# A change to a kernel

A Trainium2 kernel in raw Bass. Each change is traced through the code before it is run; then its result is given, and at the end why.

## The inputs

The reference program's inputs, by name, type and shape:

~~~text
L0_attn_x: float32 [1, 4096, 256]
L0_attn_Wq: float32 [256, 256]
L0_attn_bq: float32 [256]
L0_attn_Wk: float32 [256, 256]
L0_attn_bk: float32 [256]
L0_attn_Wv: float32 [256, 256]
L0_attn_bv: float32 [256]
L0_attn_Wo: float32 [256, 256]
L0_attn_bo: float32 [256]
L0_attn_dp_w1: float32 [256, 128]
L0_attn_dp_b1: float32 [128]
L0_attn_ln_g: float32 [128]
L0_attn_ln_b: float32 [128]
L0_attn_dp_w2: float32 [128, 1]
L0_attn_dp_b2: float32 [1]
L0_attn_g_w1: float32 [1, 16]
L0_attn_g_b1: float32 [16]
L0_attn_g_w2: float32 [16, 1]
L0_attn_g_b2: float32 [1]
L0_ffn_w_shared_in: float32 [256, 512]
L0_ffn_w_shared_out: float32 [256, 256]
L0_ffn_w1_shared: float32 [256, 512]
L0_ffn_w2: float32 [8, 256, 256]
L0_ffn_w_gate: float32 [256, 8]
L0_ffn_gate_bias: float32 [8]
L0_c: float32 [1, 256]
L0_wmod: float32 [256, 1536]
L1_attn_Wq: float32 [256, 256]
L1_attn_Wk: float32 [256, 256]
L1_attn_Wv: float32 [256, 256]
L1_attn_Wb: float32 [256, 4]
L1_attn_Wgamma: float32 [256, 4]
L1_attn_rot_logit: float32 [4]
L1_attn_conv_q: float32 [256, 4]
L1_attn_conv_k: float32 [256, 4]
L1_attn_conv_v: float32 [256, 4]
L1_attn_o_norm_w: float32 [64]
L1_attn_Wo: float32 [256, 256]
L1_attn_frac_conv_w: float32 [4, 256, 2]
L1_attn_frac_gate_w: float32 [256, 1]
L1_attn_frac_gate_b: float32 [1]
L1_attn_mixer_norm_w: float32 [256]
L1_ffn_weight_q: int8 [256, 256]
L1_ffn_weight_scale: float32 [256]
L1_ffn_bias: float32 [256]
L1_c: float32 [1, 256]
L1_wmod: float32 [256, 1536]
~~~

## The kernel

This version passes the check below. Parts that the changes do not touch are left out, as marked.

~~~python
import concourse.bass as bass
from concourse import mybir
from contextlib import ExitStack
F32 = mybir.dt.float32
BF16 = mybir.dt.bfloat16
ACT = mybir.ActivationFunctionType
ALU = mybir.AluOpType
AX = mybir.AxisListType
P = 128
S, E = 4096, 256
T = S // P
G = S // 512
J = 4
EH = E // P
H, DH = 16, 16
HID = 128
GW = 16
LN_EPS = 1e-5
NEG = -1e30
class Steps:
    def __init__(self, *names, back=1):
        self.primed = back * len(names)
        self.at = {n: i + 1 for i, n in enumerate(names)}
        self.n = len(names)
    def __call__(self, turn, name):
        return turn * self.n + self.primed + self.at[name]
def bcast(ap, n):
    return ap.rearrange("(o c) -> o c", o=1).broadcast_to([n, ap.shape[0]])
def setup(nc, k, d, sb, sem):
    ld = sem("loaded_weights")
    n_ld = [0]
    def load(q, dst, src):
        q.dma_start(dst, src, allow_slow_non_contiguous=True).then_inc(ld, 16)
        n_ld[0] += 16
# ... lines 35 to 45 left out
    with ExitStack() as st:
# ... lines 47 to 54 left out
        rows = [(0, 2), (0, 5), (1, 2), (1, 5), (1, 4), (1, 3)]
# ... lines 56 to 71 left out
        def _(dve):
# ... lines 73 to 86 left out
            nc.vector.tensor_scalar(k["cb1"][:], rowp[:, 4, 0:E], 1.0, None, ALU.add)
            nc.vector.tensor_copy(k["sb1"][:], rowp[:, 5, 0:E]).then_inc(v_done, 1)
            dve.wait_ge(v_done, 2)
            for l in (0, 1):
                for w in (1, 4):
                    nc.vector.tensor_scalar(k[f"mod{l}"][:, 2 * w:2 * w + 2], k[f"mod{l}"][:, 2 * w:2 * w + 2],
                                            1.0, None, ALU.add)
# ... lines 94 to 96 left out
            nc.vector.tensor_scalar(tmp[:], tmp[:], -1.0, None, ALU.add).then_inc(v_done, 1)
            dve.wait_ge(v_done, 4)
            for i, name in enumerate(("ga0", "gb0", "ga1", "gb1")):
# ... lines 100 to 102 left out
        def _(pe):
# ... lines 104 to 107 left out
                        nc.tensor.matmul(colp[:, l, m:m + 1], wm[l][:, h, m * P:(m + 1) * P],
                                         k[f"silu{l}"][:, h:h + 1], start=(h == 0), stop=(h == 1))
            for i, (l, w) in enumerate(rows):
                for h in range(EH):
# ... lines 112 to 121 stand in the diff
        def ps(n, s, t=F32):
            return st.enter_context(nc.psum_tensor(f"project_{n}", s, t))
        wqk = sb("wqk", [P, EH, 2, E])
# ... lines 125 to 170 stand in the diff
                cols = bass.ds(g * 512, 512)
                sp.wait_ge(ad, A(g, "hi_3"))
                sp.sem_inc(sheld, 1)
                sp.dma_start(qk_out[0][:, :, cols], hi[:]).then_inc(hi_out, 16)
                sp.wait_ge(ad, A(g, "mid_3"))
                sp.dma_start(qk_out[1][:, :, cols], mid[:]).then_inc(mid_out, 16)
                sp.wait_ge(pd, 4 * g + 8)
                sp.dma_start(qk_out[2][:, :, cols], lo[:]).then_inc(lo_out, 16)
            sp.wait_ge(hi_out, 16 * G + 16)
            sp.wait_ge(mid_out, 16 * G + 16)
            sp.wait_ge(lo_out, 16 * G + 16)
        @block.scalar
        def _(act):
# ... lines 184 to 215 stand in the diff
            nc.gpsimd.memset(v17[:, :, :, DH:DH + 1], 1.0).then_inc(pd, 4)
            with pool.Fori(0, G) as g:
                for m in range(4):
                    pool.wait_ge(ad, A(g, f"mid_{m}"))
                    pool.wait_ge(lo_out, 16 * g + 16)
# ... lines 221 to 259 stand in the diff
                for j in range(J):
                    last = nc.vector.bn_aggr(hmv[:, j, :], hs6[:, j, :])
                last.then_inc(vd, 1)
                dve.wait_ge(ad, A(g, "hstd"))
# ... lines 264 to 325 stand in the diff
    QPARTS = (0, 1, 2, 0, 1, 0)
    BLK = 1024
    NPT = 4
    units = []
# ... lines 330 to 336 left out
    last_of = [max(i for i, u in enumerate(units) if u[0] == s) for s in range(2)]
    pieces = [(i, c, min(512, P * (i + 1) - 512 * c)) for i in range(T) for c in range(i // 4 + 1)]
# ... lines 339 to 343 left out
    NB = 3
    TURNS = H // NB
    with ExitStack() as st:
        def sb(n, s, t=F32):
            return st.enter_context(nc.sbuf_tensor(f"attn_{n}", s, t))
        def ps(n, s, t=F32):
            return st.enter_context(nc.psum_tensor(f"attn_{n}", s, t))
        KX = [sb(f"KX{b}", [P, S], BF16) for b in range(NB)]
        QX = [sb(f"QX{b}", [P, S], BF16) for b in range(NB)]
        VH = [sb(f"VH{b}", [P, T, DH + 1]) for b in range(NB)]
# ... lines 354 to 356 left out
        pm = sb("pm", [P, T, 8]); nm = sb("nm", [P, T])
        nmT = sb("nmT", [32, P]); rT = sb("rT", [32, P])
        parts = sb("parts", [32, 3, P], BF16)
        ES = [ps(f"ES{b}", [P, BLK]) for b in range(2)]
        MS = [ps(f"MS{b}", [P, 512]) for b in range(3)]
        OP = ps("OP", [P, 512])
        held = sem("pool_held")
        mask_in, ready = sem("mask_in"), sem("attn_ready")
        loaded = [sem(f"qk_loaded{b}") for b in range(NB)]
        max_scores, max_taken, negmax = sem("max_scores"), sem("max_taken"), sem("negmax")
        split, v_copied, max_rows = sem("max_split"), sem("v_copied"), sem("max_rows")
        exp_scores, exp_done, pv_done = sem("exp_scores"), sem("exp_done"), sem("pv_done")
        o_evac, o_out = sem("o_evac"), [sem(f"o_out{s}") for s in range(2)]
        sheld = sem("attn_sp_held")
        block = st.enter_context(nc.Block())
# ... lines 372 to 377 stand in the diff
                                 qk_dram[KPARTS[r]][bass.ds(E + h * DH, DH), :]).then_inc(loaded[b], 16)
                    sp.dma_start(QX[b][DH * r:DH * r + DH, :],
                                 qk_dram[QPARTS[r]][bass.ds(h * DH, DH), :]).then_inc(loaded[b], 16)
            def store(h, s):
                sp.wait_ge(o_evac, 2 * h + s + 3)
                sp.sem_inc(sheld, 1)
                for j in range(4):
                    sp.dma_start(ot_dram[bass.ds(h * (DH + 1), DH + 1), 2048 * s + 512 * j:2048 * s + 512 * j + 512],
                                 OS[s][32 * j:32 * j + DH + 1, :]).then_inc(o_out[s], 16)
            def turn(h, b, more):
                store(h, 0)
                if more:
                    sp.wait_ge(exp_scores, NE * h + NE)
                    sp.sem_inc(sheld, 1)
                    load(h + NB, b)
                store(h, 1)
            for s in range(2):
# ... lines 395 to 402 stand in the diff
            for h in range(H - 1 - NB, H):
                turn(h, h % NB, h + NB < H)
            for s in range(2):
                sp.wait_ge(o_out[s], 64 * H + 64 + 64 * s)
        @block.gpsimd
        def _(pool):
            for b in range(NB):
                nc.gpsimd.memset(KX[b][ROWS:MAXR, :], 1.0).then_inc(ready, 1)
            def split_max(h, b):
                pool.wait_ge(pv_done, NE * h + NE)
                nc.gpsimd.tensor_copy(VH[b][:].rearrange("p t (o c) -> p t o c", o=1),
                                      v17[:, :, bass.ds(h, 1), :]).then_inc(v_copied, 1)
                pool.wait_ge(max_taken, NM * h + NM)
                pool.sem_inc(held, 1)
                nc.gpsimd.tensor_scalar(parts[:, 0, :], nmT[:], 1.0, None, ALU.mult).then_inc(split, 1)
                pool.wait_ge(split, 4 * h + 5)
                nc.gpsimd.tensor_tensor(rT[:], nmT[:], parts[:, 0, :], ALU.subtract).then_inc(split, 1)
                pool.wait_ge(split, 4 * h + 6)
                pool.sem_inc(held, 1)
                nc.gpsimd.tensor_scalar(parts[:, 1, :], rT[:], 1.0, None, ALU.mult).then_inc(split, 1)
                pool.wait_ge(split, 4 * h + 7)
                nc.gpsimd.tensor_tensor(parts[:, 2, :], rT[:], parts[:, 1, :], ALU.subtract).then_inc(split, 1)
                pool.wait_ge(split, 4 * h + 8)
                pool.sem_inc(held, 1)
# ... lines 427 to 432 stand in the diff
                    split_max(NB * i + b, b)
            split_max(H - 1, (H - 1) % NB)
        @block.scalar
        def _(act):
            def take_out(e, pv_count, out_count):
# ... lines 438 to 443 stand in the diff
                    w = q1 - q0
                    act.wait_ge(exp_scores, NE * h + u + 1)
                    act.wait_ge(pv_done, NE * h + u - NPT + 1 + 3 * NE)
                    nc.scalar.activation(PT[u % NPT][:, BLK - w:], ES[u % 2][:, BLK - w:], ACT.Exp,
                                         scale=DH ** -0.5).then_inc(exp_done, 1)
# ... lines 449 to 452 left out
            take_out(1, NE * H + 3 * NE, 64 * H + 64)
        @block.vector
        def _(dve):
# ... lines 456 to 458 left out
            nc.vector.memset(pm[:], NEG).then_inc(ready, 1)
            with dve.Fori(0, H) as h:
                for n, (i, c, w) in enumerate(pieces):
                    dve.wait_ge(max_scores, NM * h + n + 1)
                    nc.vector.tensor_reduce(pm[:, i, c:c + 1], MS[n % 3][:, 0:w], AX.X, ALU.max).then_inc(max_taken, 1)
                dve.wait_ge(max_taken, NM * h + NM - 1)
                nc.vector.tensor_reduce(nm[:], pm[:], AX.X, ALU.max, negate=True).then_inc(negmax, 1)
                dve.wait_ge(max_scores, NM * h + NM)
                dve.wait_ge(split, 4 * h + 4)
                nc.vector.tensor_copy(nmT[:], MS[(NM - 1) % 3][0:T, 0:P]).then_inc(max_taken, 1)
        @block.tensor
        def _(pe):
            def max_piece(h, b, n):
# ... lines 472 to 476 left out
                if n == NM - 1:
                    pe.wait_ge(negmax, h + 1)
                    nc.tensor.transpose(MS[n % 3][0:T, 0:P], nm[:], k["ident"][:]).then_inc(max_scores, 1)
# ... lines 480 to 528 left out
            pe.wait_ge(ready, NB + 1)
# ... lines 530 to 535 left out
            def turn(h, i, b):
                more = b is not None
                b = b or 0
                if more:
                    pe.wait_ge(loaded[(b + 1) % NB], LOADS * (i + 1 + (b + 1) // NB))
                for u in range(NE):
# ... lines 542 to 546 left out
                    elif more:
                        scores(h + 1, (b + 1) % NB, u + 2 - NE)
# ... lines 549 to 552 left out
            with pe.Fori(0, TURNS) as i:
                for b in range(NB):
                    turn(NB * i + b, i, b)
            turn(H - 1, TURNS, None)
NEXP = 8
def layer0_weights(nc, d, sb, sem):
# ... lines 559 to 562 left out
    wl = sem("w3_loaded")
    def issue(sp):
        def w(dst, src):
            sp.dma_start(dst, src).then_inc(wl, 16)
        w(wo[:], d["L0_attn_Wo"].rearrange("(h p) n -> p h n", p=P))
        w(bo[:], d["L0_attn_bo"].rearrange("(o n) -> o n", o=1))
        w(w_in[:, :, 0, :], d["L0_ffn_w_shared_in"].rearrange("(h p) n -> p h n", p=P))
        w(w_in[:, :, 1, :], d["L0_ffn_w1_shared"].rearrange("(h p) n -> p h n", p=P))
        w(w_so[:], d["L0_ffn_w_shared_out"].rearrange("(h p) n -> p h n", p=P))
        for h in range(EH):
            w(w2[:, h, :, :], d["L0_ffn_w2"][:, h * P:(h + 1) * P, :].rearrange("e p n -> p e n"))
        w(wg[:], d["L0_ffn_w_gate"].rearrange("(h p) n -> p h n", p=P))
# ... lines 575 to 581 stand in the diff
    V = Steps("lmax", "lsub", "esum", "erec", "p", "gt", "eq", "eqm", "cnt", "rank", "w", "s_0", "s_1", "s_2", "s_3",
              *[f"acc_{j}_{e}" for j in range(J) for e in range(NEXP + 1)])
    A = Steps("exp", "sg_0", "sg_1", "sg_2", "sg_3")
    M = Steps("lg", "ab_0", "ab_1", "ab_2", "ab_3",
              *[n for j in range(J) for n in (f"sh_{j}", *[f"ex_{j}_{e}" for e in range(NEXP // 2)])])
    with ExitStack() as st:
        def sb(n, s, t=F32):
            return st.enter_context(nc.sbuf_tensor(f"l0out_{n}", s, t))
        def ps(n, s, t=F32):
            return st.enter_context(nc.psum_tensor(f"l0out_{n}", s, t))
        wo, bo, w_in, w_so, w2, wg, bg, lower, wl = weights
        OTg = sb("OTg", [P, EH, 512]); LB = sb("LB", [P, EH, 512])
        st6 = sb("st6", [P, J, 6]); mv = sb("mv", [P, J, 2]); sd = sb("sd", [P, J]); rs = sb("rs", [P, J])
        eps = sb("eps", [P, 1])
        xn = sb("xn", [P, J, E]); hT = sb("hT", [P, EH, 512])
# ... lines 597 to 600 left out
        tp = ps("tp", [P, EH, 512]); ring = ps("ring", [P, 4, 512]); shp = ps("shp", [P, 512]); lgp = ps("lgp", [P, 512])
        scaled, eps_set = sem("w3_scaled"), sem("eps_set")
        ol = sem("attn_loaded")
        vd, ad, md, held = sem("p3_dve"), sem("p3_act"), sem("p3_pe"), sem("p3_held")
        fvd, fad, fmd = sem("p3_front_dve"), sem("p3_front_act"), sem("p3_front_pe")
        sheld = sem("l0out_sp_held")
        block = st.enter_context(nc.Block())
        NWL = 16 * 10
        ot3 = ot_dram.rearrange("(h r) q -> h r q", r=DH + 1)
        @block.sync
        def _(sp):
            def load(g):
                cols = bass.ds(g * 512, 512)
                for h in range(EH):
                    hs = slice(8 * h, 8 * h + 8)
# ... lines 616 to 621 stand in the diff
                load(g)
        @block.gpsimd
        def _(pool):
            nc.gpsimd.memset(eps[:], LN_EPS).then_inc(eps_set, 1)
        @block.scalar
        def _(act):
            act.wait_ge(eps_set, 1)
            def front(g):
                act.wait_ge(fvd, FV(g, "aggr"))
                nc.scalar.activation(sd[:], mv[:, :, 1], ACT.Sqrt, bias=eps[:]).then_inc(fad, 1)
                act.wait_ge(fmd, FM(g, "tp"))
                for h in range(EH):
                    last = nc.scalar.activation(hT[:, h, :], tp[:, h, :], ACT.Identity,
                                                bias=k["mod0"][:, 6 + h:7 + h], scale=k["mod0"][:, 8 + h:9 + h])
                last.then_inc(fad, 1)
            def network(g):
                act.wait_ge(vd, V(g, "lsub"))
                nc.scalar.activation(lx[:], lx[:], ACT.Exp).then_inc(ad, 1)
                for i in range(4):
                    act.wait_ge(md, M(g, f"ab_{i}"))
# ... lines 642 to 645 left out
                    nc.scalar.activation(sg[:, i % 2, :], ring[:, 2 * (i % 2), :], ACT.Silu).then_inc(ad, 1)
            act.sem_inc(ad, A.primed)
# ... lines 648 to 653 left out
        def _(dve):
# ... lines 655 to 665 left out
            def divide(g, part):
                if part < 2:
                    dve.wait_ge(ol, 64 * g + 64)
                    nc.vector.reciprocal(LB[:, part, :], LB[:, part, :]).then_inc(fvd, 1)
                else:
                    dve.wait_ge(fvd, FV(g, "rl_1"))
                    nc.vector.tensor_tensor(OTg[:], OTg[:], LB[:], ALU.mult).then_inc(fvd, 1)
            def residual(g):
                xt = x_res[:, bass.ds(g * J, J), :]
                dve.wait_ge(fmd, FM(g, "wo"))
# ... lines 676 to 678 left out
                last.then_inc(fvd, 1)
                dve.wait_ge(fvd, FV(g, "x1"))
                dve.sem_inc(held, 1)
# ... lines 682 to 689 left out
            def normalise(g):
                xt = x_res[:, bass.ds(g * J, J), :]
                dve.wait_ge(fad, FA(g, "std"))
                nc.vector.reciprocal(rs[:], sd[:]).then_inc(fvd, 1)
                dve.wait_ge(fvd, FV(g, "rstd"))
                for j in range(J):
                    last = nc.vector.tensor_scalar(xn[:, j, :], xt[:, j, :], mv[:, j, 0:1], rs[:, j:j + 1],
                                                   ALU.subtract, ALU.mult)
                last.then_inc(fvd, 1)
# ... lines 699 to 762 left out
        def _(pe):
            pe.wait_ge(scaled, 1)
            def project(g, first=False):
                if not first:
                    pe.wait_ge(fad, FA(g - 1, "hT"))
                pe.wait_ge(fvd, FV(g, "att"))
                for j in range(J):
                    dst = tp[:, j // 2, (j % 2) * E:(j % 2) * E + E]
                    nc.tensor.matmul(dst, k["ones"][0:1, :], bo[:], start=True, stop=False)
                    for h in range(EH):
                        last = nc.tensor.matmul(dst, OTg[:, h, j * P:(j + 1) * P], wo[:, h, :],
                                                start=False, stop=(h == 1))
                last.then_inc(fmd, 1)
            def turn_over(g):
                pe.wait_ge(fvd, FV(g, "xn"))
                for h in range(EH):
                    for j in range(J):
                        last = nc.tensor.transpose(tp[:, h, j * P:(j + 1) * P], xn[:, j, h * P:(h + 1) * P],
                                                   k["ident"][:])
                last.then_inc(fmd, 1)
            def network(g):
                pe.wait_ge(fad, FA(g, "hT"))
                pe.wait_ge(vd, V(g - 1, f"acc_{J - 1}_0"))
                for j in range(J):
                    dst = lgp[:, j * NEXP:(j + 1) * NEXP]
# ... lines 788 to 836 left out
HB, DK = 4, 64
# ... lines 838 to 840 left out
def layer1_weights(nc, d, sb, sem):
# ... lines 842 to 844 left out
    wl = sem("w4_loaded")
    def issue(sp):
        def w(dst, src):
            sp.dma_start(dst, src, allow_slow_non_contiguous=True).then_inc(wl, 16)
        for i, n in enumerate(("Wq", "Wk", "Wv")):
            w(wq[:, :, i, :], d[f"L1_attn_{n}"].rearrange("(h p) n -> p h n", p=P))
        w(wl9[:, :, 0:4], d["L1_attn_Wb"].rearrange("(h p) n -> p h n", p=P))
        w(wl9[:, :, 4:8], d["L1_attn_Wgamma"].rearrange("(h p) n -> p h n", p=P))
        w(wl9[:, :, 8:9], d["L1_attn_frac_gate_w"].rearrange("(h p) n -> p h n", p=P))
        w(b9[:, 8:9], d["L1_attn_frac_gate_b"].rearrange("(o n) -> o n", o=1))
        for i, n in enumerate(("conv_q", "conv_k", "conv_v")):
            w(cw[:, 2 * i:2 * i + 2, :], d[f"L1_attn_{n}"].rearrange("(h p) n -> p h n", p=P))
        for i in range(4):
            for h in range(EH):
                w(fw[:, h, i, :], d["L1_attn_frac_conv_w"][i, h * P:(h + 1) * P, :])
        w(mw[:], bcast(d["L1_attn_mixer_norm_w"], P))
        w(mix[:], bcast(d["L1_attn_rot_logit"], P))
        w(trim[:], d["c_trim"])
    return (wq, wl9, b9, cw, fw, mw, mix, trim, wl), issue
def layer1_front(nc, k, d, sem, x_res, gam, kn_dram, vk_dram, a_dram, qk_dram, weights):
    AV = Steps("stats", "aggr", "rstd", "xn", *[f"fr_{h}_{t}" for t in range(5) for h in range(2)],
               *[f"cv_{m}_{t}" for a in (0, 2, 4) for t in range(TAPS) for m in (a, a + 1)], "frr", "frg", "frx")
    BV = Steps(*[f"vb_{j}" for j in range(J)], "t1", "t2", "t3", "t4", "ra", "rb", "sc", "ro", "ss", "rr", "nrm",
               *[f"A_{j}" for j in range(J)])
    AA = Steps("std", "halo", "hT", *[f"pre_{m}" for m in range(6)], "sig", *[f"silu_{m}" for m in range(6)], "fstd")
    BA = Steps(*[f"X_{j}" for j in range(J)], "sq", "sstd", *[f"qkT_{j}" for j in range(J)])
    AM = Steps("tp", *[f"pr_{m}" for m in range(6)], "lg", "ftp")
# ... lines 872 to 874 left out
    with ExitStack() as st:
        def sb(n, s, t=F32):
            return st.enter_context(nc.sbuf_tensor(f"front_{n}", s, t))
        def ps(n, s, t=F32):
            return st.enter_context(nc.psum_tensor(f"front_{n}", s, t))
        wq, wl9, b9, cw, fw, mw, mix, trim, wl = weights
        f1 = sb("f1", [P, EH]); omx = sb("omx", [P, HB])
        st6 = sb("st6", [P, J, 6]); mv = sb("mv", [P, J, 2]); sd = sb("sd", [P, J]); rs = sb("rs", [P, J])
        eps = sb("eps", [P, 2])
        xn = sb("xn", [P, J, E]); hT = sb("hT", [P, EH, 8 + 512])
# ... lines 885 to 887 left out
        X = sb("X", [P, J, 2, HB, DK]); XR = sb("XR", [P, J, 2, HB, DK]); SQ = sb("SQ", [P, J, 2, HB, DK])
# ... lines 889 to 896 left out
        tp = ps("tp", [P, EH, 512]); pr = ps("pr", [P, 2, 512]); nat = ps("nat", [P, 2, 512]); gp = ps("gp", [P, 2, 512])
# ... lines 898 to 900 left out
        held, sheld, pheld = sem("p4_held"), sem("p4_sp_held"), sem("p4_pool_held")
# ... lines 902 to 907 left out
        def _(sp):
            for s in xout:
                sp.sem_inc(s, 16 * CT if s is xout[2] else 16)
            def load(g):
                tiles = bass.ds(g * J, J)
                sp.dma_start(cs[:, 0, :, :], cos_v[:, tiles, :]).then_inc(csl, 16)
                sp.dma_start(cs[:, 1, :, :], sin_v[:, tiles, :]).then_inc(csl, 16)
# ... lines 915 to 996 left out
        def _(act):
# ... lines 998 to 1008 left out
            def modulate(g):
                act.wait_ge(aad, AA(g, "halo"))
                act.wait_ge(amd, AM(g, "tp"))
                for h in range(EH):
                    last = nc.scalar.activation(hT[:, h, 8:], tp[:, h, :], ACT.Identity,
                                                bias=k["mod1"][:, h:h + 1], scale=k["mod1"][:, 2 + h:3 + h])
                last.then_inc(aad, 1)
# ... lines 1016 to 1107 left out
            def normalise(g):
                xt = x_res[:, bass.ds(g * J, J), :]
                dve.wait_ge(aad, AA(g, "std"))
                nc.vector.reciprocal(rs[:], sd[:]).then_inc(avd, 1)
                dve.wait_ge(avd, AV(g, "rstd"))
                for j in range(J):
                    last = nc.vector.tensor_scalar(xn[:, j, :], xt[:, j, :], mv[:, j, 0:1], rs[:, j:j + 1],
                                                   ALU.subtract, ALU.mult)
                last.then_inc(avd, 1)
# ... lines 1117 to 1230 left out
            def turn_over(g):
                pe.wait_ge(avd, AV(g, "xn"))
                for h in range(EH):
                    for j in range(J):
                        last = nc.tensor.transpose(tp[:, h, j * P:(j + 1) * P], xn[:, j, h * P:(h + 1) * P],
                                                   k["ident"][:])
                last.then_inc(amd, 1)
            def project(g):
                pe.wait_ge(aad, AA(g, "hT"))
                for m in range(6):
                    if m >= 2:
                        pe.wait_ge(aad, AA(g, f"pre_{m - 2}"))
                    for h in range(EH):
                        last = nc.tensor.matmul(pr[:, m % 2, :], wq[:, h, m // 2, (m % 2) * P:(m % 2) * P + P],
                                                hT[:, h, 8:], start=(h == 0), stop=(h == 1))
                    last.then_inc(amd, 1)
# ... lines 1247 to 1322 left out
        al, unit, prod, row, out = sem("a_loaded"), sem("unit_set"), sem("products"), sem("rows_done"), sem("tt_out")
# ... lines 1324 to 1351 left out
def delta_rule(nc, k, d, sem, gam, o_all, kn_dram, vk_dram, qk_dram, tt_dram):
# ... lines 1353 to 1356 left out
    MF = Steps("at", "uw", "qe", "mt", "b", back=2)
    MT_ = Steps("ob", "rec_0", "rec_1", "rec_2", "rec_3", "o", back=2)
    LB = 11
    with ExitStack() as st:
        def sb(n, s, t=F32):
            return st.enter_context(nc.sbuf_tensor(f"delta_{n}", s, t))
        def ps(n, s, t=F32):
            return st.enter_context(nc.psum_tensor(f"delta_{n}", s, t))
# ... lines 1365 to 1381 left out
        wl, gm_done, gm_mm, gm_cp = sem("w5_loaded"), sem("gm_done"), sem("gm_mm"), sem("gm_copied")
# ... lines 1383 to 1386 left out
        held, sheld, aheld = sem("p5_pool_held"), sem("p5_sp_held"), sem("p5_act_held")
        block = st.enter_context(nc.Block())
        @block.sync
        def _(sp):
# ... lines 1391 to 1394 left out
            def load(t, b):
                one = bass.ds(t, 1)
                q = loaded[b]
                sp.dma_start(KN[b][:].rearrange("p h c -> p (h c)"), kn_dram[:, one, :]).then_inc(q, 16)
                sp.dma_start(VK[b][:].rearrange("p h c -> p (h c)"), vk_dram[:, one, :]).then_inc(q, 16)
                sp.dma_start(QK[b][:].rearrange("p a b c -> p (a b c)"), qk_dram[:, one, :]).then_inc(q, 16)
                for c in range(CT):
                    r = slice(C * c, C * c + C)
                    sp.dma_start(KBD[b][r, :, c, :], kn_dram[r, one, :].rearrange("p o (h c) -> p (o h) c", h=HB))\
                        .then_inc(q, 16)
                    sp.dma_start(TTb[b][r, :, r], tt_dram[one, HB * c:HB * c + HB, :]
                                 .rearrange("o h (x i) -> x (o h) i", i=C)).then_inc(q, 16)
# ... lines 1407 to 1621 left out
def layer1_back(nc, k, d, sem, x_res, o_all, out):
    V = Steps("ss", "rr", "on", "x3", "stats", "aggr", "rstd", "xn", "amax", "xs", "ri", "qr", "q", "qT", "y", "out")
    A = Steps("sq", "ostd", "oT", "std")
    M = Steps("otp", "wo", "qtp", "lin")
    O = Steps("hm", "ha", "x3b")
    with ExitStack() as st:
        def sb(n, s, t=F32):
            return st.enter_context(nc.sbuf_tensor(f"back_{n}", s, t))
        def ps(n, s, t=F32):
            return st.enter_context(nc.psum_tensor(f"back_{n}", s, t))
# ... lines 1632 to 1634 left out
        SQ = sb("SQ", [P, J, E]); ss = sb("ss", [P, J * HB]); osd = sb("osd", [P, J * HB]); rr = sb("rr", [P, J * HB, 1])
        on = sb("on", [P, J, E]); oT = sb("oT", [P, EH, 512])
        st6 = sb("st6", [P, J, 6]); mv = sb("mv", [P, J, 2]); sd = sb("sd", [P, J]); rs = sb("rs", [P, J])
        xn = sb("xn", [P, J, E]); h4 = sb("h4", [P, J, E])
# ... lines 1639 to 1643 left out
        wl, wready, eps_set, out_sent = sem("w6_loaded"), sem("w6_ready"), sem("eps6_set"), sem("out_sent")
        vd, ad, md, od = sem("p6_dve"), sem("p6_act"), sem("p6_pe"), sem("p6_pool")
        held, held2, sheld, aheld = (sem(f"p6_{n}_held") for n in ("dve", "pool", "sp", "act"))
# ... lines 1647 to 1665 left out
        def _(pool):
            nc.gpsimd.memset(eps[:], LN_EPS).then_inc(eps_set, 1)
            row = lambda a: a[:].rearrange("p (o c) -> p o c", o=1).broadcast_to([P, J, E])
# ... lines 1669 to 1694 left out
        def _(dve):
# ... lines 1696 to 1705 left out
            with dve.Fori(0, G) as g:
                xt = x_res[:, bass.ds(g * J, J), :]
                ot = o_all[:, bass.ds(g * J, J), :]
# ... lines 1709 to 1751 left out
                nc.vector.tensor_scalar(qb[:], q32[:], -MAGIC, 127.0, ALU.add, ALU.min).then_inc(vd, 1)
                dve.wait_ge(md, M(g, "qtp"))
                nc.vector.tensor_scalar(qT[:], qtp[:], -128.0, None, ALU.max).then_inc(vd, 1)
                dve.wait_ge(md, M(g, "lin"))
# ... lines 1756 to 1762 left out
                nc.vector.tensor_tensor(y[:], y[:], x3b[:], ALU.add).then_inc(vd, 1)
        @block.tensor
        def _(pe):
# ... lines 1766 to 1772 left out
            pe.sem_inc(md, M.primed)
            with pe.Fori(0, G) as g:
# ... lines 1775 to 1779 left out
                last.then_inc(md, 1)
                pe.wait_ge(ad, A(g, "oT"))
# ... lines 1782 to 1785 left out
                last.then_inc(md, 1)
# ... lines 1787 to 1791 left out
                last.then_inc(md, 1)
# ... lines 1793 to 1797 left out
                last.then_inc(md, 1)
def build(nc, d, out):
    qk_parts = nc.dram_tensor("qk_parts", [3, 2 * E, S], BF16, kind="Internal").ap()
    ot = nc.dram_tensor("attn_out", [H * (DH + 1), S], F32, kind="Internal").ap()
    kn = nc.dram_tensor("k_natural", [P, T, E], F32, kind="Internal").ap()
    vk = nc.dram_tensor("vk_beta", [P, T, 2 * E], F32, kind="Internal").ap()
    qk = nc.dram_tensor("kq_transposed", [P, T, 2 * E], F32, kind="Internal").ap()
    am = nc.dram_tensor("a_blocks", [G, CT, J, HB, C, C], F32, kind="Internal").ap()
    tt = nc.dram_tensor("t_blocks", [T, CT * HB, C * C], F32, kind="Internal").ap()
    with ExitStack() as st:
        def sb(n, s, t):
            return st.enter_context(nc.sbuf_tensor(n, s, t))
        def sem(n):
            return st.enter_context(nc.semaphore(n))
        k = {}
# ... lines 1813 to 1823 stand in the diff
        o_all = sb("o_all", [P, T, E], F32)
        delta_rule(nc, k, d, sem, gam, o_all, kn, vk, qk, tt)
        layer1_back(nc, k, d, sem, x_res, o_all, out)
def constants():
# ... lines 1828 to 1832 left out
    same = i[:, None] // C == i[None, :] // C
    return {
        "c_ident": np.eye(P, dtype=np.float32),
        "c_mask": np.stack([late, late.T]),
# ... lines 1837 to 1862 left out
~~~

## The check

Each version is built for the chip and then run in the instruction-level simulator with its race detector on. The run must end, and the outputs must be finite and agree with the reference within bounds. A version can fail by a data race, a semaphore race, a deadlock, NaN or inf, wrong values, a read of memory that it has not written, or a refusal by the build. The simulator fills memory that was never written with NaN and refuses most reads of bytes that still belong to an earlier tile.

## Change 1, to the kernel above

~~~diff
--- before.py
+++ after.py
@@ -112,10 +112,13 @@
                     last = nc.tensor.matmul(rowp[:, i, 0:E], k[f"silubc{l}"][:, h, :],
                                             wm[l][:, h, w * E:(w + 1) * E], start=(h == 0), stop=(h == 1))
             last.then_inc(mm_done, 1)
-def project(nc, k, d, sem, x_res, v17, qk_dram):
-    V = Steps("stats", "aggr", "rstd", "xn", "r1_0", "r1_1", "r1_2", "r1_3", "v", "haggr", "hrstd", "hn")
-    A = Steps("std", "hT", "hi_0", "mid_0", "hi_1", "mid_1", "hi_2", "mid_2", "hi_3", "mid_3", "hstd")
-    M = Steps("tp", "qk_0", "qk_1", "qk_2", "qk_3", "vh_01", "vh_23")
+def project(nc, k, d, sem, x_res, v17, HD, qk_dram):
+    FV = Steps("stats", "aggr", "rstd", "xn")
+    FA = Steps("std", "hT")
+    FM = Steps("tp")
+    V = Steps("r1_0", "r1_1", "r1_2", "r1_3", "v", "haggr", "hrstd", "hn")
+    A = Steps("hi_0", "mid_0", "hi_1", "mid_1", "hi_2", "mid_2", "hi_3", "mid_3", "hstd")
+    M = Steps("qk_0", "qk_1", "qk_2", "qk_3", "vh_0", "vh_1", "vh_2", "vh_3")
     with ExitStack() as st:
         def sb(n, s, t=F32):
             return st.enter_context(nc.sbuf_tensor(f"project_{n}", s, t))
@@ -125,46 +128,31 @@
         wvh = sb("wvh", [P, EH, E + HID])
         bqk = sb("bqk", [P, 4])
         bvh = sb("bvh", [1, E + HID])
-        rows = sb("rows", [P, 3, HID])
-        grow = sb("grow", [P, 3, GW])
-        g2 = sb("g2", [P, 2])
         st6 = sb("st6", [P, J, 6]); mv = sb("mv", [P, J, 2]); sd = sb("sd", [P, J]); rs = sb("rs", [P, J])
         hs6 = sb("hs6", [P, J, 6]); hmv = sb("hmv", [P, J, 2]); hsd = sb("hsd", [P, J]); hrs = sb("hrs", [P, J])
         xn = sb("xn", [P, J, E])
         hT = sb("hT", [P, EH, 512])
         hi = sb("hi", [P, 4, 512], BF16); mid = sb("mid", [P, 4, 512], BF16); lo = sb("lo", [P, 4, 512], BF16)
         r1 = sb("r1", [P, 4, 512])
-        HD = sb("HD", [P, T, HID])
-        G1 = sb("G1", [P, T, GW])
-        drift = sb("drift", [P, T]); gate = sb("gate", [P, T])
         eps = sb("eps", [P, 1])
-        tp = ps("tp", [P, EH, 512]); qkp = ps("qkp", [P, 4, 512]); vhp = ps("vhp", [P, 2, 512])
+        tp = ps("tp", [P, EH, 512]); qkp = ps("qkp", [P, 2, 512]); vhp = ps("vhp", [P, 4, 512])
         xl, wl = sem("x_loaded"), sem("w1_loaded")
         vd, ad, md, pd = sem("p1_dve"), sem("p1_act"), sem("p1_pe"), sem("p1_pool")
         hi_out, mid_out, lo_out = sem("hi_out"), sem("mid_out"), sem("lo_out")
-        vd2, ad2, held = sem("p1b_dve"), sem("p1b_act"), sem("aggr_held")
+        fvd, fad, fmd = sem("p1_front_dve"), sem("p1_front_act"), sem("p1_front_pe")
+        held = sem("aggr_held")
         sheld = sem("project_sp_held")
         block = st.enter_context(nc.Block())
         qk_out = [part.rearrange("(m p) n -> p m n", p=P) for part in qk_dram]
         @block.sync
         def _(sp):
-            for h in range(1):
-                sp.dma_start(wqk[:, :, 0, :], d["L0_attn_Wq"].rearrange("(h p) n -> p h n", p=P)).then_inc(wl, 16)
-                sp.dma_start(wqk[:, :, 1, :], d["L0_attn_Wk"].rearrange("(h p) n -> p h n", p=P)).then_inc(wl, 16)
-                sp.dma_start(wvh[:, :, 0:E], d["L0_attn_Wv"].rearrange("(h p) n -> p h n", p=P)).then_inc(wl, 16)
-                sp.dma_start(wvh[:, :, E:], d["L0_attn_dp_w1"].rearrange("(h p) n -> p h n", p=P)).then_inc(wl, 16)
+            for dst, name in ((wqk[:, :, 0, :], "Wq"), (wqk[:, :, 1, :], "Wk"), (wvh[:, :, 0:E], "Wv"),
+                              (wvh[:, :, E:], "dp_w1")):
+                sp.dma_start(dst, d[f"L0_attn_{name}"].rearrange("(h p) n -> p h n", p=P)).then_inc(wl, 16)
             sp.dma_start(bqk[:, 0:2], d["L0_attn_bq"].rearrange("(h p) -> p h", p=P), allow_slow_non_contiguous=True).then_inc(wl, 16)
             sp.dma_start(bqk[:, 2:4], d["L0_attn_bk"].rearrange("(h p) -> p h", p=P), allow_slow_non_contiguous=True).then_inc(wl, 16)
             sp.dma_start(bvh[:, 0:E], d["L0_attn_bv"].rearrange("(o n) -> o n", o=1)).then_inc(wl, 16)
             sp.dma_start(bvh[:, E:], d["L0_attn_dp_b1"].rearrange("(o n) -> o n", o=1)).then_inc(wl, 16)
-            for i, n in enumerate(("ln_g", "ln_b")):
-                sp.dma_start(rows[:, i, :], bcast(d[f"L0_attn_{n}"], P)).then_inc(wl, 16)
-            sp.dma_start(rows[:, 2, :], bcast(d["L0_attn_dp_w2"].rearrange("a o -> (a o)"), P)).then_inc(wl, 16)
-            sp.dma_start(grow[:, 0, :], bcast(d["L0_attn_g_w1"].rearrange("o a -> (o a)"), P)).then_inc(wl, 16)
-            sp.dma_start(grow[:, 1, :], bcast(d["L0_attn_g_b1"], P)).then_inc(wl, 16)
-            sp.dma_start(grow[:, 2, :], bcast(d["L0_attn_g_w2"].rearrange("a o -> (a o)"), P)).then_inc(wl, 16)
-            sp.dma_start(g2[:, 0:1], bcast(d["L0_attn_dp_b2"], P)).then_inc(wl, 16)
-            sp.dma_start(g2[:, 1:2], bcast(d["L0_attn_g_b2"], P)).then_inc(wl, 16)
             for out in (hi_out, mid_out, lo_out):
                 sp.sem_inc(out, 16)
             with sp.Fori(0, G) as g:
@@ -184,32 +172,38 @@
             xv = d["L0_attn_x"].rearrange("o (t p) c -> p (o t) c", p=P)
             for g in range(G):
                 act.dma_start(x_res[:, J * g:J * g + J, :], xv[:, J * g:J * g + J, :]).then_inc(xl, 16)
-            act.wait_ge(wl, 16 * 16)
+            act.wait_ge(wl, 16 * 8)
             act.wait_ge(pd, 4)
-            act.sem_inc(ad, A.primed)
-            with act.Fori(0, G) as g:
-                act.wait_ge(vd, V(g, "aggr"))
-                nc.scalar.activation(sd[:], mv[:, :, 1], ACT.Sqrt, bias=eps[:]).then_inc(ad, 1)
-                act.wait_ge(md, M(g, "tp"))
+            def spread(g):
+                act.wait_ge(fvd, FV(g, "aggr"))
+                nc.scalar.activation(sd[:], mv[:, :, 1], ACT.Sqrt, bias=eps[:]).then_inc(fad, 1)
+            def modulate(g):
+                act.wait_ge(fmd, FM(g, "tp"))
                 for h in range(EH):
                     last = nc.scalar.activation(hT[:, h, :], tp[:, h, :], ACT.Identity,
                                                 bias=k["mod0"][:, h:h + 1], scale=k["mod0"][:, 2 + h:3 + h])
-                last.then_inc(ad, 1)
+                last.then_inc(fad, 1)
+            def parts(g, more):
                 for m in range(4):
+                    if m == 2 and more:
+                        spread(g + 1)
                     act.wait_ge(md, M(g, f"qk_{m}"))
                     act.wait_ge(hi_out, 16 * g + 16)
-                    nc.scalar.activation(hi[:, m, :], qkp[:, m, :], ACT.Identity, bias=bqk[:, m:m + 1]).then_inc(ad, 1)
+                    nc.scalar.activation(hi[:, m, :], qkp[:, m % 2, :], ACT.Identity, bias=bqk[:, m:m + 1])\
+                        .then_inc(ad, 1)
                     act.wait_ge(vd, V(g, f"r1_{m}"))
                     act.wait_ge(mid_out, 16 * g + 16)
                     nc.scalar.activation(mid[:, m, :], r1[:, m, :], ACT.Copy).then_inc(ad, 1)
                 act.wait_ge(vd, V(g, "haggr"))
                 nc.scalar.activation(hsd[:], hmv[:, :, 1], ACT.Sqrt, bias=eps[:]).then_inc(ad, 1)
-            act.wait_ge(vd2, 2)
-            nc.scalar.activation(HD[:], HD[:], ACT.Gelu).then_inc(ad2, 1)
-            act.wait_ge(vd2, 6)
-            nc.scalar.activation(G1[:], G1[:], ACT.Gelu).then_inc(ad2, 1)
-            act.wait_ge(vd2, 8)
-            nc.scalar.activation(gate[:], gate[:], ACT.Tanh, bias=g2[:, 1:2]).then_inc(ad2, 1)
+            act.sem_inc(ad, A.primed)
+            act.sem_inc(fad, FA.primed)
+            spread(0)
+            modulate(0)
+            with act.Fori(0, G - 1) as g:
+                parts(g, True)
+                modulate(g + 1)
+            parts(G - 1, False)
         @block.gpsimd
         def _(pool):
             nc.gpsimd.memset(eps[:], LN_EPS)
@@ -221,39 +215,36 @@
                     nc.gpsimd.tensor_tensor(lo[:, m, :], r1[:, m, :], mid[:, m, :], ALU.subtract).then_inc(pd, 1)
         @block.vector
         def _(dve):
-            dve.sem_inc(vd, V.primed)
-            with dve.Fori(0, G) as g:
+            def normalise(g):
                 xt = x_res[:, bass.ds(g * J, J), :]
-                dve.wait_ge(xl, 16 * G)
                 for j in range(J):
                     last = nc.vector.bn_stats(st6[:, j, :], xt[:, j, :])
-                last.then_inc(vd, 1)
-                dve.wait_ge(vd, V(g, "stats"))
-                dve.wait_ge(ad, A(g - 1, "std"))
+                last.then_inc(fvd, 1)
+                dve.wait_ge(fvd, FV(g, "stats"))
+                dve.wait_ge(fad, FA(g - 1, "std"))
                 dve.sem_inc(held, 1)
                 for j in range(J):
                     last = nc.vector.bn_aggr(mv[:, j, :], st6[:, j, :])
-                last.then_inc(vd, 1)
-                dve.wait_ge(ad, A(g, "std"))
-                nc.vector.reciprocal(rs[:], sd[:]).then_inc(vd, 1)
-                dve.wait_ge(vd, V(g, "rstd"))
-                dve.wait_ge(md, M(g - 1, "tp"))
+                last.then_inc(fvd, 1)
+                dve.wait_ge(fad, FA(g, "std"))
+                nc.vector.reciprocal(rs[:], sd[:]).then_inc(fvd, 1)
+                dve.wait_ge(fvd, FV(g, "rstd"))
+                dve.wait_ge(fmd, FM(g - 1, "tp"))
                 for j in range(J):
                     last = nc.vector.tensor_scalar(xn[:, j, :], xt[:, j, :], mv[:, j, 0:1], rs[:, j:j + 1],
                                                    ALU.subtract, ALU.mult)
-                last.then_inc(vd, 1)
-                for m in range(4):
-                    dve.wait_ge(ad, A(g, f"hi_{m}"))
-                    dve.wait_ge(pd, 4 * g + m + 1)
-                    nc.vector.scalar_tensor_tensor(r1[:, m, :], qkp[:, m, :], bqk[:, m:m + 1], hi[:, m, :],
-                                                   ALU.add, ALU.subtract).then_inc(vd, 1)
-                for j in range(J):
-                    if j % 2 == 0:
-                        dve.wait_ge(md, M(g, "vh_01" if j == 0 else "vh_23"))
-                    src = vhp[:, j % 2, :] if j < 2 else tp[:, j % 2, :]
+                last.then_inc(fvd, 1)
+            def rest(g, m):
+                dve.wait_ge(ad, A(g, f"hi_{m}"))
+                dve.wait_ge(pd, 4 * g + m + 1)
+                nc.vector.scalar_tensor_tensor(r1[:, m, :], qkp[:, m % 2, :], bqk[:, m:m + 1], hi[:, m, :],
+                                               ALU.add, ALU.subtract).then_inc(vd, 1)
+            def values(g):
+                for j in range(J):
+                    dve.wait_ge(md, M(g, f"vh_{j}"))
                     nc.vector.tensor_copy(v17[:, bass.ds(g * J + j, 1), :, 0:DH],
-                                          src[:, 0:E].rearrange("p (o h c) -> p o h c", o=1, c=DH))
-                    last = nc.vector.bn_stats(hs6[:, j, :], src[:, E:E + HID])
+                                          vhp[:, j, 0:E].rearrange("p (o h c) -> p o h c", o=1, c=DH))
+                    last = nc.vector.bn_stats(hs6[:, j, :], vhp[:, j, E:E + HID])
                 last.then_inc(vd, 1)
                 dve.wait_ge(vd, V(g, "v"))
                 dve.sem_inc(held, 1)
@@ -264,62 +255,117 @@
                 nc.vector.reciprocal(hrs[:], hsd[:]).then_inc(vd, 1)
                 dve.wait_ge(vd, V(g, "hrstd"))
                 for j in range(J):
-                    src = vhp[:, j % 2, :] if j < 2 else tp[:, j % 2, :]
                     last = nc.vector.tensor_scalar(HD[:, bass.ds(g * J + j, 1), :],
-                                                   src[:, E:E + HID].rearrange("p (o c) -> p o c", o=1),
+                                                   vhp[:, j, E:E + HID].rearrange("p (o c) -> p o c", o=1),
                                                    hmv[:, j, 0:1], hrs[:, j:j + 1], ALU.subtract, ALU.mult)
                 last.then_inc(vd, 1)
-            row = lambda i: rows[:, i:i + 1, :].broadcast_to([P, T, HID])
-            wide = lambda i: grow[:, i:i + 1, :].broadcast_to([P, T, GW])
-            dve.wait_ge(vd, V(G - 1, "hn"))
-            nc.vector.tensor_tensor(HD[:], HD[:], row(0), ALU.mult).then_inc(vd2, 1)
-            dve.wait_ge(vd2, 1)
-            nc.vector.tensor_tensor(HD[:], HD[:], row(1), ALU.add).then_inc(vd2, 1)
-            dve.wait_ge(ad2, 1)
-            nc.vector.tensor_tensor(HD[:], HD[:], row(2), ALU.mult).then_inc(vd2, 1)
-            dve.wait_ge(vd2, 3)
-            nc.vector.tensor_reduce(drift[:], HD[:], AX.X, ALU.add).then_inc(vd2, 1)
-            dve.wait_ge(vd2, 4)
-            dr = drift[:].rearrange("p (t o) -> p t o", o=1).broadcast_to([P, T, GW])
-            nc.vector.scalar_tensor_tensor(G1[:], dr, g2[:, 0:1], wide(0), ALU.add, ALU.mult).then_inc(vd2, 1)
-            dve.wait_ge(vd2, 5)
-            nc.vector.tensor_tensor(G1[:], G1[:], wide(1), ALU.add).then_inc(vd2, 1)
-            dve.wait_ge(ad2, 2)
-            nc.vector.tensor_tensor(G1[:], G1[:], wide(2), ALU.mult).then_inc(vd2, 1)
-            dve.wait_ge(vd2, 7)
-            nc.vector.tensor_reduce(gate[:], G1[:], AX.X, ALU.add).then_inc(vd2, 1)
-            dve.wait_ge(ad2, 3)
-            vv = v17[:, :, :, 0:DH]
-            nc.vector.tensor_tensor(vv, vv, gate[:].rearrange("p (t o c) -> p t o c", o=1, c=1)
-                                    .broadcast_to([P, T, H, DH]), ALU.mult).then_inc(vd2, 1)
+            dve.wait_ge(xl, 16 * G)
+            dve.sem_inc(fvd, FV.primed)
+            dve.sem_inc(vd, V.primed)
+            normalise(0)
+            with dve.Fori(0, G - 1) as g:
+                for m in range(2):
+                    rest(g, m)
+                normalise(g + 1)
+                for m in range(2, 4):
+                    rest(g, m)
+                values(g)
+            for m in range(4):
+                rest(G - 1, m)
+            values(G - 1)
         @block.tensor
         def _(pe):
-            pe.wait_ge(wl, 16 * 16)
-            pe.sem_inc(md, M.primed)
-            with pe.Fori(0, G) as g:
-                pe.wait_ge(vd, V(g, "xn"))
-                pe.wait_ge(vd, V(g - 1, "hn"))
+            def turn_over(g):
+                pe.wait_ge(fvd, FV(g, "xn"))
                 for h in range(EH):
                     for j in range(J):
                         last = nc.tensor.transpose(tp[:, h, j * P:(j + 1) * P], xn[:, j, h * P:(h + 1) * P],
                                                    k["ident"][:])
-                last.then_inc(md, 1)
-                pe.wait_ge(ad, A(g, "hT"))
+                last.then_inc(fmd, 1)
+            def products(g):
+                pe.wait_ge(fad, FA(g, "hT"))
                 for m in range(4):
-                    pe.wait_ge(vd, V(g - 1, f"r1_{m}"))
+                    pe.wait_ge(vd, V(g, f"r1_{m - 2}") if m >= 2 else V(g - 1, f"r1_{m + 2}"))
                     for h in range(EH):
-                        last = nc.tensor.matmul(qkp[:, m, :], wqk[:, h, m // 2, (m % 2) * P:(m % 2) * P + P],
+                        last = nc.tensor.matmul(qkp[:, m % 2, :], wqk[:, h, m // 2, (m % 2) * P:(m % 2) * P + P],
                                                 hT[:, h, :], start=(h == 0), stop=(h == 1))
                     last.then_inc(md, 1)
-                for j in range(J):
-                    dst = (vhp if j < 2 else tp)[:, j % 2, 0:E + HID]
+                pe.wait_ge(vd, V(g - 1, "hn"))
+                for j in range(J):
+                    dst = vhp[:, j, 0:E + HID]
                     nc.tensor.matmul(dst, k["ones"][0:1, :], bvh[:], start=True, stop=False)
                     for h in range(EH):
                         last = nc.tensor.matmul(dst, hT[:, h, j * P:(j + 1) * P], wvh[:, h, :],
                                                 start=False, stop=(h == 1))
-                    if j % 2:
-                        last.then_inc(md, 1)
-def attention(nc, k, d, sem, v17, qk_dram, ot_dram, later_loads=()):
+                    last.then_inc(md, 1)
+            pe.wait_ge(wl, 16 * 8)
+            pe.sem_inc(md, M.primed)
+            pe.sem_inc(fmd, FM.primed)
+            turn_over(0)
+            with pe.Fori(0, G - 1) as g:
+                products(g)
+                turn_over(g + 1)
+            products(G - 1)
+class Gate:
+    def __init__(self, nc, d, sb, sem, v17, HD):
+        self.nc, self.d, self.v17, self.HD = nc, d, v17, HD
+        self.rows = sb("gate_rows", [P, 3, HID])
+        self.grow = sb("gate_grow", [P, 3, GW])
+        self.g2 = sb("gate_g2", [P, 2])
+        self.G1 = sb("gate_G1", [P, T, GW])
+        self.gate = sb("gate_gate", [P, T])
+        self.wl, self.pd, self.ad = sem("gate_loaded"), sem("gate_pool"), sem("gate_act")
+    def load(self, sp):
+        d, wl = self.d, self.wl
+        for i, n in enumerate(("ln_g", "ln_b")):
+            sp.dma_start(self.rows[:, i, :], bcast(d[f"L0_attn_{n}"], P)).then_inc(wl, 16)
+        sp.dma_start(self.rows[:, 2, :], bcast(d["L0_attn_dp_w2"].rearrange("a o -> (a o)"), P)).then_inc(wl, 16)
+        sp.dma_start(self.grow[:, 0, :], bcast(d["L0_attn_g_w1"].rearrange("o a -> (o a)"), P)).then_inc(wl, 16)
+        sp.dma_start(self.grow[:, 1, :], bcast(d["L0_attn_g_b1"], P)).then_inc(wl, 16)
+        sp.dma_start(self.grow[:, 2, :], bcast(d["L0_attn_g_w2"].rearrange("a o -> (a o)"), P)).then_inc(wl, 16)
+        sp.dma_start(self.g2[:, 0:1], bcast(d["L0_attn_dp_b2"], P)).then_inc(wl, 16)
+        sp.dma_start(self.g2[:, 1:2], bcast(d["L0_attn_g_b2"], P)).then_inc(wl, 16)
+    def on_act(self, act):
+        act.wait_ge(self.pd, 2)
+        self.nc.scalar.activation(self.HD[:], self.HD[:], ACT.Gelu).then_inc(self.ad, 1)
+        act.wait_ge(self.pd, 13)
+        self.nc.scalar.activation(self.G1[:], self.G1[:], ACT.Gelu).then_inc(self.ad, 1)
+        act.wait_ge(self.pd, 18)
+        self.nc.scalar.activation(self.gate[:], self.G1[:, :, 0], ACT.Tanh, bias=self.g2[:, 1:2]).then_inc(self.ad, 1)
+    def on_pool(self, pool):
+        nc, HD, G1, pd = self.nc, self.HD, self.G1, self.pd
+        row = lambda i: self.rows[:, i:i + 1, :].broadcast_to([P, T, HID])
+        wide = lambda i: self.grow[:, i:i + 1, :].broadcast_to([P, T, GW])
+        def sum_over(a, width, done):
+            while width > 1:
+                width //= 2
+                nc.gpsimd.tensor_tensor(a[:, :, 0:width], a[:, :, 0:width], a[:, :, width:2 * width],
+                                        ALU.add).then_inc(pd, 1)
+                done += 1
+                pool.wait_ge(pd, done)
+        pool.wait_ge(self.wl, 16 * 8)
+        nc.gpsimd.tensor_tensor(HD[:], HD[:], row(0), ALU.mult).then_inc(pd, 1)
+        pool.wait_ge(pd, 1)
+        nc.gpsimd.tensor_tensor(HD[:], HD[:], row(1), ALU.add).then_inc(pd, 1)
+        pool.wait_ge(self.ad, 1)
+        nc.gpsimd.tensor_tensor(HD[:], HD[:], row(2), ALU.mult).then_inc(pd, 1)
+        pool.wait_ge(pd, 3)
+        sum_over(HD, HID, 3)
+        nc.gpsimd.tensor_scalar(HD[:, :, 0:1], HD[:, :, 0:1], self.g2[:, 0:1], None, ALU.add).then_inc(pd, 1)
+        pool.wait_ge(pd, 11)
+        nc.gpsimd.tensor_tensor(G1[:], HD[:, :, 0:1].broadcast_to([P, T, GW]), wide(0), ALU.mult).then_inc(pd, 1)
+        pool.wait_ge(pd, 12)
+        nc.gpsimd.tensor_tensor(G1[:], G1[:], wide(1), ALU.add).then_inc(pd, 1)
+        pool.wait_ge(self.ad, 2)
+        nc.gpsimd.tensor_tensor(G1[:], G1[:], wide(2), ALU.mult).then_inc(pd, 1)
+        pool.wait_ge(pd, 14)
+        sum_over(G1, GW, 14)
+        pool.wait_ge(self.ad, 3)
+        vv = self.v17[:, :, :, 0:DH]
+        nc.gpsimd.tensor_tensor(vv, vv, self.gate[:].rearrange("p (t o c) -> p t o c", o=1, c=1)
+                                .broadcast_to([P, T, H, DH]), ALU.mult).then_inc(pd, 1)
+        pool.wait_ge(pd, 19)
+def attention(nc, k, d, sem, v17, qk_dram, ot_dram, gate=None, later_loads=None):
     ROWS = 6 * DH
     MAXR = ROWS + 3
     KPARTS = (0, 0, 0, 1, 1, 2)
@@ -372,6 +418,8 @@
         @block.sync
         def _(sp):
             sp.dma_start(maskf[:], d["c_mask"].rearrange("a p n -> p a n")).then_inc(mask_in, 16)
+            if gate:
+                gate.load(sp)
             def load(h, b):
                 for r in range(6):
                     sp.dma_start(KX[b][DH * r:DH * r + DH, :],
@@ -395,8 +443,8 @@
                 sp.sem_inc(o_out[s], 64 + 64 * s)
             for b in range(NB):
                 load(b, b)
-            for issue in later_loads:
-                issue(sp)
+            if later_loads:
+                later_loads(sp)
             with sp.Fori(0, TURNS - 1) as i:
                 for b in range(NB):
                     turn(NB * i + b, b, True)
@@ -427,6 +475,9 @@
                 for r in range(3):
                     pool.dma_start(QX[b][ROWS + r:ROWS + r + 1, :].rearrange("o (t c) -> o t c", c=P),
                                    parts[:, r, :]).then_inc(max_rows, 16)
+            if gate:
+                pool.wait_ge(ready, NB + 1)
+                gate.on_pool(pool)
             pool.sem_inc(split, 4)
             with pool.Fori(0, TURNS) as i:
                 for b in range(NB):
@@ -438,6 +489,8 @@
                 act.wait_ge(pv_done, pv_count)
                 act.wait_ge(o_out[e], out_count)
                 nc.scalar.activation(OS[e][:], OP[:], ACT.Copy).then_inc(o_evac, 1)
+            if gate:
+                gate.on_act(act)
             act.sem_inc(o_evac, 1)
             with act.Fori(0, H) as h:
                 for u, (s, kt, q0, q1) in enumerate(units):
@@ -575,7 +628,7 @@
         w(bg[:], d["L0_ffn_gate_bias"].rearrange("(o n) -> o n", o=1))
         w(lower[:], d["c_lower"].rearrange("(o a) b -> o a b", o=1).broadcast_to([P, NEXP, NEXP]))
     return (wo, bo, w_in, w_so, w2, wg, bg, lower, wl), issue
-def layer0_out(nc, k, d, sem, x_res, ot_dram, weights):
+def layer0_out(nc, k, d, sem, x_res, ot_dram, weights, later_loads=None):
     FV = Steps("rl_0", "rl_1", "att", "x1", "stats", "aggr", "rstd", "xn", back=0)
     FA = Steps("std", "hT", back=0)
     FM = Steps("wo", "tp", back=0)
@@ -616,6 +669,8 @@
                     sp.dma_start(OTg[:, h, :], ot3[hs, 0:DH, cols]).then_inc(ol, 16)
                     sp.dma_start(LB[:, h, :], ot3[hs, DH:DH + 1, cols].broadcast_to([8, DH, 512])).then_inc(ol, 16)
             load(0)
+            if later_loads:
+                later_loads(sp)
             with sp.Fori(1, G) as g:
                 sp.wait_ge(fmd, FM(g - 1, "wo"))
                 sp.sem_inc(sheld, 1)
@@ -1813,11 +1868,17 @@
         setup(nc, k, d, sb, sem)
         x_res = sb("x_res", [P, T, E], F32)
         weights0, issue0 = layer0_weights(nc, d, sb, sem)
+        with ExitStack() as attn:
+            def wide(n, s, t=F32):
+                return attn.enter_context(nc.sbuf_tensor(n, s, t))
+            v17 = wide("v17", [P, T, H, DH + 1])
+            HD = wide("drift_hidden", [P, T, HID])
+            gate = Gate(nc, d, wide, sem, v17, HD)
+            parts = [qk_parts[i] for i in range(3)]
+            project(nc, k, d, sem, x_res, v17, HD, parts)
+            attention(nc, k, d, sem, v17, parts, ot, gate, issue0)
         weights1, issue1 = layer1_weights(nc, d, sb, sem)
-        with nc.sbuf_tensor("v17", [P, T, H, DH + 1], F32) as v17:
-            project(nc, k, d, sem, x_res, v17, [qk_parts[i] for i in range(3)])
-            attention(nc, k, d, sem, v17, [qk_parts[i] for i in range(3)], ot, (issue0, issue1))
-        layer0_out(nc, k, d, sem, x_res, ot, weights0)
+        layer0_out(nc, k, d, sem, x_res, ot, weights0, issue1)
         gam = sb("gam", [P, T, HB], F32)
         layer1_front(nc, k, d, sem, x_res, gam, kn, vk, am, qk, weights1)
         solve_chunks(nc, k, d, sem, am, tt)
~~~

### Trace

1. Inventory, in the diff's order.
- `project` step tables: split into front `FV/FA/FM` and main `V/A/M`, with four `vh_j` steps.
- Buffers: gate tensors leave `project`; `HD` becomes an argument; `qkp` shrinks to 2 banks, `vhp` grows to 4; semaphores `fvd/fad/fmd` replace `vd2/ad2`.
- SP: 8 weight loads remain on `wl`.
- ACT: `spread`, `modulate`, `parts`, rotated by one trip. DVE: `normalise`, `rest`, `values`, rotated. PE: `turn_over`, `products`, rotated.
- `Gate`: 8 loads, a chain on GpSimd (`pd`) and ACT (`ad`), writing `HD`, `G1`, `gate`, `v17`.
- `attention`: calls the gate on SP, pool and ACT; `later_loads` is now one callable.
- `layer0_out`: issues layer 1's weights after `load(0)`.
- `build`: `v17`, `HD` and the gate live in an inner stack; `weights1` is allocated after it closes.

2. Load counts. The tuple loop gives 4 DMAs, `bqk` 2, `bvh` 2: 8, so `wait_ge(wl, 16 * 8)` is the full total on ACT and PE. `f"L0_attn_{name}"` with "dp_w1" yields the old key. DVE reads `bqk` only after `A(g, "hi_m")`, which follows ACT's wait. Closed.

3. Step arithmetic. `FV` has n=4, primed 4; `FA` n=2, primed 2; `FM` n=1, primed 1; `V` n=8; `A` n=9; `M` n=8. At g=0: `FA(-1,"std")` = 1, `FM(-1,"tp")` = 1, `V(-1,"r1_2")` = 3, `V(-1,"r1_3")` = 4, `V(-1,"hn")` = 8. All are met by priming, and each semaphore is raised by one engine only. Every increment is in the table's order: `fad` goes std(0), hT(0), std(1), hT(1), and so on; `ad` has nine per trip.

4. Does the rotation deadlock? First trip:
- DVE runs stats(0) and aggr(0); ACT `spread(0)` raises `fad` to 3; DVE finishes xn(0), `fvd` 8; PE transposes, `fmd` 2; ACT `modulate(0)`, `fad` 4; PE writes qk_0 and qk_1.
- ACT hi_0, DVE r1_0, ACT mid_0, then the same for 1. ACT then reaches `spread(1)` at m=2, needing `FV(1,"aggr")` = 10. DVE is then in `normalise(1)`, whose aggr needs only `FA(0,"std")` = 3. ACT supplies std(1), and DVE's xn(1) needs `FM(0,"tp")` = 2, already met.
- PE writes qk_2 after `V(0,"r1_0")`, qk_3 after r1_1; the `vh_j` products follow. ACT then runs hi_2 to mid_3, DVE rest 2 and 3 and `values(0)`, ACT hstd, and `modulate(1)` after PE's `turn_over(1)`.

A middle trip g=3 has the same shape; SP's output waits concern group 2 only, which is complete by data flow. With G=8 the loop covers 0..6; the tail `parts(7, False)`, rests, `values(7)`, `products(7)` need no further front. No cycle.

5. `qkp` with two banks: can PE overwrite a bank still being read? qk_2 shares a bank with qk_0; its wait on `r1_0` means DVE's read is done, and DVE itself waited for `hi_0`, ACT's read of that bank. In the next trip qk_0 waits `V(g-1,"r1_2")`, qk_1 waits `r1_3`. ACT and DVE never read one bank together, since `rest` waits for `hi_m`. The PSUM collision rule is kept by completion increments.

6. `vhp`: four banks, 384 columns each, inside 512. Its first write in trip g waits `V(g-1,"hn")`, the last read of the previous contents. While DVE reads bank 0 after `vh_0`, PE writes bank 1. `start=True` clears only its own bank. Banks total 2+2+4 = 8.

7. `tp` and `hT`. `tp` is rewritten by `turn_over(g+1)` after `products(g)` waited for `FA(g,"hT")`. Is `hT` rewritten by `modulate(g+1)` while vh matmuls of g still read it? ACT waits on `fmd`, not `md`, so the order rests on PE: `turn_over(g+1)` follows `products(g)`. The Trainium skill's TensorE page says matmuls start and complete in program order, and a transpose is a matmul there. The increment on the last transpose therefore follows all products. Closed by `act.wait_ge(fmd, FM(g, "tp"))`.

8. DVE's small buffers. `bn_aggr(g+1)` rewrites `mv`, last read by xn(g): `FV(g+1,"stats")` counts past xn(g), and the ACT reader is covered by `FA(g,"std")`. `xn` is protected by `FM(g,"tp")`. `rs` is covered by the same stats wait. `sd` is rewritten only after aggr(g+1), past reciprocal(g). `hmv` and `hs6` are held by `vd` and `A(g-1,"hstd")`. `mid` is rewritten after `r1_m`, which waits `pd` 4g+m+1, exactly lo(g-1,m).

9. Gate counts. Three row operations: 3; `sum_over(HD,128)` seven halvings: 10; bias: 11; G1 product and add: 12, 13; product: 14; `sum_over(G1,16)` four: 18; `v17` product: 19. ACT waits 2, 13 and 18; pool waits `ad` 1, 2 and 3 before touching each result. Each halving waits for its predecessor. `g2` is read by ACT after `pd` 18, which follows `pool.wait_ge(self.wl, 16 * 8)`; loads number 2+1+3+2 = 8. The first pool read of `HD` follows `ready` NB+1 = 4: three KX memsets plus DVE's `pm` memset, which comes after DVE's last `hn` on its FIFO queue. The final total of `ready` matches PE's own wait.

10. Legality on GpSimd: all gate operands are SBUF fp32, with at most three free dims; `v17` is viewed as [P,T,H,DH] with a 17-element step and `gate` as a zero-step broadcast. In-place operands coincide exactly. `G1[:, :, 0]` gives ACT [P,T], matching `gate`.

11. Does the gate block attention? ACT waits for pool, pool for SP's loads and DVE's memset. SP issues the mask and gate loads before any wait on ACT. DVE's later work waits on `split`, primed after the gate, and `VH` copies in `split_max` come after `pd` 19, so they read gated values. No cycle in printed lines.

12. Space in attention. Added: `HD` 16384, gate 3912 bytes; removed: layer 1 weights, guessed at no more than about 15 KiB. The total cannot be formed, because the allocations at lines 354 to 356 and 559 to 562 are left out. The net growth is at least a few KiB, so this remains a risk rather than a finding.

13. `weights1` takes addresses freed by the inner stack. Its loads are issued inside `layer0_out`'s block, after attention's block has finished using `v17`. The `wl` count is unchanged. `issue0` still makes the 10 loads that `NWL` names.

14. Weighing. No fault found in the printed lines. The riskiest new access is ACT's overwrite of `hT` in `modulate(g+1)`, closed by the `fmd` wait with PE's in-order completion; next is GpSimd's read of `HD`, closed by `pool.wait_ge(ready, NB + 1)`. The unformed space total is the main residue. The forecast is a pass.

Verdict before the run: it passes the check (chance of passing: 82 in 100).

### Result

The version passed the check.

## Why change 1 passed

A near version failed with a data race:

~~~text
RaceCondition: Serialization hazard (Pool instruction with Q7 core 0 writing SBUF partitions 96-111 then Pool instruction with Q7 core 6 writing SBUF partitions 96-111): the earlier instruction is Pool instruction #50 and engine Pool is only synchronized with Pool instructions through #47 when the current instruction issues; two Q7 cores both reading, or both writing, the same 16 SBUF partitions at the same time can corrupt data and hang the Pool engine (seen on trn2 hardware). Make the Pool engine wait for the earlier instruction's completion before it issues the current one.
Earlier instruction:
[cut]
~~~

From that version to this one:

~~~diff
--- before.py
+++ after.py
@@ -477,4 +477,5 @@
                                    parts[:, r, :]).then_inc(max_rows, 16)
             if gate:
+                pool.wait_ge(ready, NB + 1)
                 gate.on_pool(pool)
             pool.sem_inc(split, 4)
~~~

The place that could most easily have broken is the hand-over on GpSimd from `nc.gpsimd.memset(KX[b][ROWS:MAXR, :], 1.0)` to the gate. `ROWS = 6 * DH` is 96 and `MAXR` is 99, so each memset starts at partition 96, and there Q7 core 0 serves 96-111. The gate's first product writes `HD[:]` from partition 0, where core 6 serves 96-111. Different tensors do not help: two cores would write the same 16 partitions with nothing ordering them.

The near version lacks `pool.wait_ge(ready, NB + 1)`, and its message reports exactly core 0, then core 6, on 96-111. Its "#50", synchronised only "through #47", is likely the last of the three memsets. The gate's own `pool.wait_ge(self.wl, 16 * 8)` counts DMAs and says nothing of those writes.

The added wait needs 4: three memsets plus the Vector engine's `pm` memset, all of which raise `ready`. A wait for 3 could be met with one KX memset unfinished; 4 cannot.

The deciding rule is the message's: Pool must wait for the earlier instruction's completion when different Q7 cores both read or both write the same 16 partitions. The GPSIMD page agrees that consecutive Pool instructions are no barrier between cores.

On a chip. No chip run of this version is shown, and a pass in the simulator leaves that open.

The trace in hindsight. Step 9 came nearest: it recounted `ready` to 4 and found the line that matters, but credited it only with ordering the first read of `HD` after the Vector engine's writes. The clash of the KX memsets with the gate's write on partitions 96-111 was not examined in step 9, in step 10's legality check, or in step 14's ranking of risks. Step 12 rested on left-out allocations and a guess of "about 15 KiB" for layer 1's weights. The result settles its space doubt: the build accepted the kernel.

To carry over. When Pool work is added behind Pool instructions whose operands start at another partition, list which Q7 core serves each 16-partition block in both, counted from the start partition. Where different cores write one block, check for a completion wait whose count cannot be met without the earlier instruction.
